# A change to a kernel

A Trainium2 kernel in raw Bass. Each change is traced through the code before it is run; then its result is given, and at the end why.

## The inputs

From the reference program:

~~~python
kernel_name = 'mk_gnn_preln_d4_gnn_r32_772ee2'
~~~

The reference program's inputs, by name, type and shape:

~~~text
x: float32 [3125, 96]
src: int32 [53125]
dst: int32 [53125]
edge_attr_4: float32 [53125, 4]
L0_gnn_W_in: float32 [96, 96]
L0_gnn_b_in: float32 [96]
L0_gnn_gcn_W: float32 [3, 96, 96]
L0_gnn_gcn_b: float32 [3, 96]
L0_gnn_W_out: float32 [96, 96]
L0_gnn_b_out: float32 [96]
L1_gnn_W_node: float32 [96, 96]
L1_gnn_b_node: float32 [96]
L1_gnn_g_node: float32 [96]
L1_gnn_beta_node: float32 [96]
L1_gnn_W_edge: float32 [4, 96]
L1_gnn_b_edge: float32 [96]
L1_gnn_g_edge: float32 [96]
L1_gnn_beta_edge: float32 [96]
L1_gnn_W_msg: float32 [288, 96]
L1_gnn_b_msg: float32 [96]
L1_gnn_g_msg: float32 [96]
L1_gnn_beta_msg: float32 [96]
L2_gnn_W: float32 [96, 96]
L2_gnn_att_src: float32 [96]
L2_gnn_att_dst: float32 [96]
L2_gnn_bias: float32 [96]
L3_gnn_Wl: float32 [96, 96]
L3_gnn_bl: float32 [96]
L3_gnn_Wr: float32 [96, 96]
L3_gnn_gamma: float32 [96]
L3_gnn_beta: float32 [96]
~~~

## The kernel

This version passes the check below. Parts that the changes do not touch are left out, as marked.

~~~python
import concourse.bass as bass
import numpy as np
from concourse import mybir
from contextlib import ExitStack
DT = mybir.dt
ALU = mybir.AluOpType
ACT = mybir.ActivationFunctionType
AX = mybir.AxisListType
N, E, D, DE = 3125, 53125, 96, 4
P = 125
B = N // P
T = E // P
W = 10
NWIN = -(-N // W)
NPAD = NWIN * W
U = 8
S = -(-(T + NWIN - 1) // U) * U
RING = 4
AHEAD = 3
SPAD = S + AHEAD
RC, RR = 5, T // 5
ROUND = 12582912.0
G = 5
NG = B // G
PB = [(b * 500, min(500, N - b * 500)) for b in range(7)]
DST = PB[-1:] + PB[:-1]
# ... lines 27 to 33 stand in the diff
def build_program(nc, x, dst_tiles, src_tiles, dst_lanes, dst_runs, src_runs, edge_attr_T, weights_T,
                  weights_msg_edge, edge_W, edge_cols, bias_rows, out):
    fp32, fp16, bf16, i32, i16, u32 = DT.float32, DT.float16, DT.bfloat16, DT.int32, DT.int16, DT.uint32
    ctx = ExitStack()
    with ctx:
        def sb(name, shape, dt):
            return ctx.enter_context(nc.sbuf_tensor(name, shape, dt))
        def sem(name):
            return ctx.enter_context(nc.semaphore(name))
        def carver(region):
            at = [0]
            def take(lanes, words):
                piece = region[0:lanes, at[0]:at[0] + words]
                at[0] += words
                assert at[0] <= region.shape[1], at[0]
                return piece
# ... lines 50 to 56 left out
        CT = sb("counts_T", [P, B, NPAD], fp16)
        CT_words = CT[:, :, :].rearrange("p b n -> p (b n)").bitcast(fp32)
        NWORDS = B * NPAD // 2
        CT_own = [CT[:, :, :].rearrange("p b n -> p (b n)")[:, 0:(B - 1) * (NPAD + P)].rearrange("p (b w) -> p b w", b=B - 1)[:, :, 0:P],
                  CT[:, B - 1:B, (B - 1) * P:B * P]]
        SETUP = 12600
        POOL_ZEROS, DVE_ZEROS = 5600, 4400
        X = sb("X", [P, B, D], fp32)
        AR = sb("arena", [128, 9125], fp32)
        ident = sb("ident", [P, P], fp32)
        identb = sb("identb", [P, P], bf16)
        ones = sb("ones", [P, P], fp32)
        iota_w = sb("iota_w", [P, B * W], i16)
        WT = sb("weights", [D + 1, 8, D], fp32)
        ROWS = sb("node_row_params", [P, 4, D], fp32)
# ... lines 72 to 74 left out
        lnm = sb("lnm", [P, B], fp32)
# ... lines 76 to 82 left out
        take = carver(CT_words[:, NWORDS - SETUP:NWORDS])
# ... lines 84 to 94 left out
        take = carver(AR)
# ... lines 96 to 110 left out
        take = carver(below_words)
# ... lines 112 to 114 left out
        iota_n = X[:, :, :].rearrange("p b c -> p (b c)").bitcast(i16)[:, 0:3126]
        take = carver(AR)
        ea = take(DE + 1, 2 * G * P).rearrange("p (s w) -> p s w", s=2)
        RE = take(D, 2 * G * P).rearrange("p (s w) -> p s w", s=2)
        squares = take(P, G * P)
        SO, Dr = (take(P, 2 * G * D).rearrange("p (s k c) -> p s k c", s=2, k=G) for _ in range(2))
# ... lines 121 to 128 left out
        src_idx = take(P, 4 * G).bitcast(i32).rearrange("p (s k) -> p s k", s=4)
        turn = take(1, 1)
        msq = same[:, 0:D]
        dst_sb = QB[:, :, :, :].rearrange("p s k c -> p (s k c)")[:, 0:T].bitcast(i32)
        tail_hot = [AR[0:P, w:w + P] for w in [*range(2400, 2400 + 4 * P, P), *range(3605, 3605 + 11 * P, P),
                                               *range(5150, 5150 + 10 * P, P)]]
# ... lines 135 to 149 stand in the diff
        dst_first = sb("dst_first", [P, 1], i32)
        H = AR[0:P, 0:2400].rearrange("p (b c) -> p b c", c=D)
        SPL = AR[0:P, 2400:4800].bitcast(fp16).rearrange("p (s b c) -> p s b c", s=2, c=D)
        take = carver(AR[:, 4800:6000])
        top_spread = take(P, P)
        maxima = take(P, len(PB))
        top, half_scale, unscale = take(P, 1), take(P, 1), take(P, 1)
        dinv_unscaled = take(P, B)
        Y = AR[0:P, 2400:4800].rearrange("p (b c) -> p b c", c=D)
        TB = AR[0:D + 1, 6000:9125]
        TMP = [AR[0:P, 6000 + n0:6000 + n0 + nn // P * D].rearrange("p (b c) -> p b c", c=D) for n0, nn in PB]
        PS = ctx.enter_context(nc.psum_tensor("PS", [128, 4096], fp32))
        PT = [PS[:, 1024 * k:1024 * k + 640].rearrange("p (k c) -> p k c", c=128) for k in range(2)]
        PO = [PS[:, 2048 + 1024 * k:2048 + 1024 * k + 640].rearrange("p (k c) -> p k c", c=128) for k in range(2)]
        psR = [PS[0:P, 1024 * k:1024 * k + 640].rearrange("p (k c) -> p k c", c=128)[:, :, 0:D] for k in (1, 2)]
# ... lines 165 to 180 stand in the diff
        attr_ones, ld_attr, sq_read, sq_total = sem("attr_ones"), sem("ld_attr"), sem("sq_read"), sem("sq_total")
        ea_ones, stat_pre, feat_free, stat_sums = sem("ea_ones"), sem("stat_pre"), sem("feat_free"), sem("stat_sums")
        edge_shift, edge_const, edge_const_psum, ld_e = sem("edge_shift"), sem("edge_const"), sem("edge_const_psum"), sem("ld_e")
        ld_ea = [sem(f"ld_ea{k}") for k in range(2)]
        ld_idx = [sem(f"ld_idx{k}") for k in range(4)]
        ld_d = [sem(f"ld_d{k}") for k in range(2)]
        st_s = [sem(f"st_s{k}") for k in range(2)]
        rows_here = [sem(f"rows_here{k}") for k in range(4)]
        pq_ready, p_stored, q_stored, q_first, d_scattered = (
            sem("pq_ready"), sem("p_stored"), sem("q_stored"), sem("q_first"), sem("d_scattered"))
        pre_psum, pre_relu, src_in, z_ready, q_step, s_step, y_done, sq_done, sq_summed, rpart_psum = (
            sem("pre_psum"), sem("pre_relu"), sem("src_in"), sem("z_ready"), sem("q_step"), sem("s_step"), sem("y_done"),
            sem("sq_done"), sem("sq_summed"), sem("rpart_psum"))
        last_idx, last_here, tails_hot, lanes_iota = sem("last_idx"), sem("last_here"), sem("tails_hot"), sem("lanes_iota")
        ld_dst, ld_last, node_part_done, layer_done = sem("ld_dst"), sem("ld_last"), sem("node_part_done"), sem("layer_done")
        def reach(eng, s, v):
            if not isinstance(v, int) or v > 0:
                eng.wait_ge(s, v)
        def chunks(eng, body):
            for c in range(5):
                body(0, c)
            with eng.Fori(0, (NCH - 9) // 4) as it:
                for c in range(5, 9):
                    body(it, c)
            for c in range(5, 9):
                body((NCH - 9) // 4, c)
        def ring(it, c, n):
# ... lines 208 to 222 stand in the diff
        step_rows, step_cols, tile_tables, step_tables, step_tables_used = (
            sem("step_rows"), sem("step_cols"), sem("tile_tables"), sem("step_tables"), sem("step_tables_used"))
        runs_below, runs_below_sum, run_rows_known, runs_counted = (
            sem("runs_below"), sem("runs_below_sum"), sem("run_rows_known"), sem("runs_counted"))
        run_rows_here = [sem(f"run_rows_here{k}") for k in range(2)]
        left_dist, left_hot = sem("left_dist"), sem("left_hot")
        onehots, step_counts, counts_added = sem("onehots"), sem("step_counts"), sem("counts_added")
        h_ready, hT_psum, hT_sbuf = sem("h_ready"), sem("hT_psum"), sem("hT_sbuf")
        prod_psum, prod_used = sem("prod_psum"), sem("prod_used")
        top_ready = sem("top_ready")
        split_ready, agg_psum, agg_sbuf = sem("split_ready"), sem("agg_psum"), sem("agg_sbuf")
        var_ready, std_ready = sem("var_ready"), sem("std_ready")
        y_ready, bn_sum = sem("y_ready"), sem("bn_sum")
        tb_ones = sem("tb_ones")
        out_ready, stored = sem("out_ready"), sem("stored")
        block = ctx.enter_context(nc.Block())
        @block.sync
        def _(sp):
# ... lines 241 to 244 left out
            with nc.allow_non_contiguous_dma(reason="the last dst of each run"):
# ... lines 246 to 250 left out
            sp.dma_start(X[:, :, :], x.rearrange("(b p) c -> p b c", p=P)).then_inc(ld_x, 16)
            for k, row in enumerate((11, 12, 13, 4)):
                sp.dma_start(ROWS[:, k, :], bias_rows[row:row + 1, :].to_broadcast([P, D])).then_inc(ld_p, 16)
# ... lines 254 to 257 left out
            def load_attr(i):
                sp.dma_start(attr[0:DE, :], edge_attr_T[:, bass.ds(i * (G * P), G * P)]).then_inc(ld_attr, 16)
                sp.dma_start(F_runs[:, bass.ds(i * G, G), :], zeros.rearrange("p (k c) -> p k c", k=G)).then_inc(d_zero, 16)
# ... lines 261 to 268 left out
            for k in range(4):
                sp.dma_start(ROWS[:, k, :], bias_rows[14 + k:15 + k, :].to_broadcast([P, D])).then_inc(ld_p, 16)
# ... lines 271 to 275 left out
            def load_idx(it, c):
                slot, used = ring(it, c, 4)
                reach(sp, rows_here[slot], used * (16 * G))
                sp.dma_start(src_idx[:, slot, :], src_runs[:, bass.ds((it * 4 + c) * G, G)]).then_inc(ld_idx[slot], 16)
# ... lines 280 to 286 left out
            def load_attr_and_dst(it, c):
                slot, i = c % 2, it * 4 + c
                reach(sp, pre_psum, i - 1)
                sp.dma_start(ea[0:DE, slot, :], edge_attr_T[:, bass.ds(i * (G * P), G * P)]).then_inc(ld_ea[slot], 16)
# ... lines 291 to 295 left out
                sp.dma_start(Dr[:, slot, :, :], F_runs[:, bass.ds(i * G, G), :]).then_inc(ld_d[slot], 16)
            def store(it, c):
                i = it * 4 + c
                sp.wait_ge(s_step, i * G + G)
                sp.dma_start(S_runs[:, bass.ds(i * G, G), :], SO[:, c % 2, :, :]).then_inc(st_s[c % 2], 16)
# ... lines 301 to 312 left out
            for k, row in enumerate((18, 19, 20, 9)):
                sp.dma_start(ROWS[:, k, :], bias_rows[row:row + 1, :].to_broadcast([P, D])).then_inc(ld_p, 16)
            sp.wait_ge(layer_done, 3)
            for k in range(2):
                sp.dma_start(ROWS[:, k, :], bias_rows[21 + k:22 + k, :].to_broadcast([P, D])).then_inc(ld_p, 16)
# ... lines 318 to 323 left out
        def _(pool):
# ... lines 325 to 329 left out
            pool.memset(ident[:, :], 0.0).then_inc(pool_consts, 1)
            pool.memset(ones[:, :], 1.0).then_inc(pool_consts, 1)
# ... lines 332 to 336 left out
            pool.tensor_copy(identb[:, :], ident[:, :]).then_inc(pool_consts, 1)
# ... lines 338 to 341 left out
            for q in range(2):
                for b in range(B):
# ... lines 344 to 346 left out
                    pool.indirect_dma_start(out=run_ring[:, n % 2, :], out_offset=None, in_=dst_runs,
                                            in_offset=bass.IndirectOffsetOnAxis(ap=row_of[:, q, b:b + 1].bitcast(u32), axis=0)
# ... lines 349 to 351 left out
            for b in range(B):
                pool.indirect_dma_start(out=F_dram, out_offset=bass.IndirectOffsetOnAxis(ap=row_of[:, 0, b:b + 1].bitcast(u32), axis=0),
# ... lines 354 to 357 left out
            pool.indirect_dma_start(out=QB[:, 0, 0, :], out_offset=None, in_=Q_dram,
                                    in_offset=bass.IndirectOffsetOnAxis(ap=dst_first[:, :].bitcast(u32), axis=0)).then_inc(q_first, 16)
            pool.wait_ge(p_stored, 16)
            pool.wait_ge(pq_ready, 3)
            def gathers(it, c):
                (slot, used), i = ring(it, c, 4), it * 4 + c
                pool.wait_ge(ld_idx[slot], used * 16 + 16)
                reach(pool, s_step, (i - 3) * G)
                reach(pool, sq_done, i - 3)
                reach(pool, turns, i)
                pool.tensor_tensor(turn, node_id[0:1, 0:1], node_id[0:1, 0:1], ALU.add).then_inc(turns, 1)
                for k in range(G):
                    pool.indirect_dma_start(out=Z[:, slot, k, :], out_offset=None, in_=P_dram,
                                            in_offset=bass.IndirectOffsetOnAxis(ap=src_idx[:, slot, k:k + 1].bitcast(u32), axis=0)
                                            ).then_inc(rows_here[slot], 16)
            chunks(pool, gathers)
            pool.wait_ge(sq_summed, NCH)
            pool.iota(iota_f, pattern=[[1, P]], base=0, channel_multiplier=0,
                      allow_small_or_imprecise_dtypes=True).then_inc(lanes_iota, 1)
            for k in range(2):
                pool.wait_ge(st_s[k], 16 * (NCH // 2 + (k == 0)))
            pool.wait_ge(last_idx, 1)
            for b in range(B):
# ... lines 381 to 391 stand in the diff
            def link(ins):
                chain[0] += 1
                ins.then_inc(dve_chain, 1)
                dve.wait_ge(dve_chain, chain[0])
            def floor_div(out, in_, d):
                link(dve.tensor_scalar(out, in_, 1.0 / d, 0.5 / d - 0.5, ALU.mult, ALU.add))
                link(dve.tensor_scalar(out, out, ROUND, ROUND, ALU.add, ALU.subtract))
# ... lines 399 to 402 left out
            link(dve.tensor_tensor(r_d, r_w1, r_w0, ALU.subtract))
# ... lines 404 to 406 left out
            link(dve.tensor_tensor(r_o, r_cum, r_d, ALU.subtract))
# ... lines 408 to 410 left out
            dve.tensor_tensor(r_v, r_w0, r_o, ALU.subtract).then_inc(step_rows, 1)
# ... lines 412 to 434 left out
            HALF = S // 2
# ... lines 436 to 454 left out
            dve.engine_nop().then_inc(feat_free, 1)
            dve.wait_ge(counts_zero, 4)
            def onehot(slot, n):
                dve.tensor_scalar(onehotR[:, slot, :], iota_w[:, :], keyR[:, bass.ds(n, 1)], None, ALU.is_equal).then_inc(onehots, 1)
            for n in range(AHEAD):
                onehot(n, n)
            dve.engine_nop().then_inc(counts_added, RING)
            def count_adds(first, steps):
                _, win = nc.values_load_multi_w_load_instructions(
# ... lines 464 to 487 left out
            def over_blocks(v, nb=B):
                return v.unsqueeze(2).to_broadcast([P, nb, D])
            def over_nodes(v, nb=B):
                return v.to_broadcast([P, nb, D])
# ... lines 492 to 519 left out
            def blocks_of(k):
                n0, nn = PB[k]
# ... lines 522 to 526 left out
            def find_scale():
                link(dve.tensor_reduce(top, maxima, AX.X, ALU.max))
                dve.tensor_scalar(top_spread, ones[:, :], top, None, ALU.mult).then_inc(top_ready, 1)
                dve.wait_ge(prod_psum, n_prod[0] + 1)
                dve.tensor_reduce(top, PO[n_prod[0] % 2][0:P, 0, 0:P], AX.X, ALU.max).then_inc(prod_used, 1)
# ... lines 532 to 568 left out
            dve.tensor_tensor(tcol[:, D:D + 1], s_(1), s_(5), ALU.subtract).then_inc(edge_const, 1)
# ... lines 570 to 583 left out
            for l in range(3):
# ... lines 585 to 588 left out
                def conv(k, bl, nb, ps):
                    dve.tensor_tensor(TMP[k], ps, over_blocks(dinv_unscaled[:, bl], nb), ALU.mult).then_inc(prod_used, 1)
# ... lines 591 to 600 left out
            def to_x(bl, ps, g):
                dve.tensor_tensor(X[:, bl, :], ps, X[:, bl, :], ALU.add).then_inc(prod_used, 1)
# ... lines 603 to 605 left out
            dve.engine_nop().then_inc(layer_done, 1)
# ... lines 607 to 610 left out
            def sum_nodes(v, row):
                dve.tensor_reduce(row, v.rearrange("p b c -> p c b"), AX.X, ALU.add).then_inc(y_ready, 1)
                n_bn[0] += 1
                dve.wait_ge(bn_sum, n_bn[0])
            def batch_norm(v, square, gamma, beta, use, then=None):
# ... lines 616 to 621 left out
                dve.tensor_scalar(scale, PS[0:P, 0:D].unsqueeze(1), 1.0 / N, BN_EPS, ALU.mult, ALU.add).then_inc(var_ready, 1)
# ... lines 623 to 642 left out
            dve.tensor_copy(row_of[:, 1, :], lnm[:, :]).then_inc(last_idx, 1)
# ... lines 644 to 651 left out
            dve.engine_nop().then_inc(pq_ready, 1)
            products(copy_to(Y))
            dve.engine_nop().then_inc(pq_ready, 1)
            dve.wait_ge(p_stored, 16)
            products(relu_to_y)
            dve.engine_nop().then_inc(pq_ready, 1)
# ... lines 658 to 663 left out
            dve.engine_nop().then_inc(node_part_done, 1)
            def step_q(it, c, k):
                slot, i = c % 2, it * 4 + c
# ... lines 667 to 693 left out
            def edge_step(it, c):
                (slot, used), i, z = ring(it, c, 4), it * 4 + c, Z[:, c % 4, :, :]
                dve.wait_ge(rpart_psum, i + 1)
                dve.wait_ge(rows_here[slot], used * (16 * G) + 16 * G)
# ... lines 698 to 715 left out
            dve.tensor_reduce(scale, msg_sq.rearrange("p (k c) -> p c k", k=G), AX.X, ALU.add).then_inc(sq_read, 1)
# ... lines 717 to 728 left out
            link(dve.tensor_tensor(H, H, over_blocks(valid[:, :]), ALU.mult))
# ... lines 730 to 732 left out
            link(dve.tensor_copy(mean, PS[0:P, 0:D]))
            link(dve.tensor_scalar(bn_rows[:, :, :], bn_rows[:, :, :], 1.0 / E, None, ALU.mult))
            link(dve.tensor_tensor(msq, mean, mean, ALU.mult))
            link(dve.tensor_tensor(scale, scale, msq, ALU.subtract))
            dve.tensor_scalar(scale, scale, 0.0, BN_EPS, ALU.max, ALU.add).then_inc(var_ready, 1)
            rsqrt(scale)
            link(dve.tensor_tensor(scale, scale, ROWS[:, 2, :], ALU.mult))
            link(dve.tensor_tensor(msq, mean, scale, ALU.mult))
            link(dve.tensor_tensor(mean, ROWS[:, 3, :], msq, ALU.subtract))
            link(dve.tensor_tensor(H, H, over_nodes(bn_rows[:, 1:2, :]), ALU.mult))
            link(dve.tensor_tensor(X[:, :, :], X[:, :, :], H, ALU.add))
            link(dve.tensor_tensor(H, over_blocks(deg[:, :]), over_nodes(bn_rows[:, 0:1, :]), ALU.mult))
            link(dve.tensor_tensor(X[:, :, :], X[:, :, :], H, ALU.add))
            dve.engine_nop().then_inc(layer_done, 1)
# ... lines 747 to 749 left out
            for k in range(2):
                link(dve.tensor_tensor(W3[:, :], WT[0:D, 0, :], ROWS[0:D, k, :], ALU.mult))
                link(dve.tensor_reduce(ecols[:, k:k + 1], W3[:, :], AX.X, ALU.add))
            dve.engine_nop().then_inc(att_w, 1)
            def to_hs(bl, ps, g):
                logit_parts = PO[n_prod[0] % 2][0:P, :, D:D + 2]
                for k, col in enumerate((a_src, a_dst)):
                    dve.tensor_copy(col[:, bl], logit_parts[:, :, k:k + 1].rearrange("p b o -> p (b o)"))
                dve.tensor_copy(HS[:, bl, 0:D], ps).then_inc(prod_used, 1)
            products(to_hs)
            link(dve.memset(HS[:, :, D:D + 1], 1.0))
# ... lines 761 to 846 stand in the diff
            dve.engine_nop().then_inc(layer_done, 1)
            layer_norm(signal=False)
            split(LN_SCALE, False)
            dve.engine_nop().then_inc(h_ready, 1)
            link(dve.tensor_scalar(lnm[:, :], deg[:, :], 1.0, LN_SCALE, ALU.max, ALU.mult))
            link(dve.reciprocal(lnm[:, :], lnm[:, :]))
            def own_part(bl, ps, g):
                dve.tensor_tensor(H[:, bl, :], ps, over_nodes(ROWS[:, 3:4, :], G), ALU.add).then_inc(prod_used, 1)
            products(own_part)
            def mean_part(k, bl, nb, ps):
                dve.tensor_tensor(TMP[k], ps, over_blocks(lnm[:, bl], nb), ALU.mult).then_inc(prod_used, 1)
# ... lines 858 to 861 left out
            batch_norm(H, Y, ROWS[:, 0:1, :], ROWS[:, 1:2, :],
                       use=lambda bl: dve.scalar_tensor_tensor(X[:, bl, :], H[:, bl, :], 0.0, X[:, bl, :], ALU.max, ALU.add
                                                               ).then_inc(out_ready, 1))
        @block.tensor
        def _(pe):
            pe.wait_ge(step_rows, 1)
            pe.wait_ge(pool_consts, 9)
            for k, r in enumerate((5, 6, 7)):
                for c in range(RC):
                    last = pe.matmul(PS[0:RR, k * RC + c:k * RC + c + 1], rows[:, r, c * RR:(c + 1) * RR], ones[0:1, 0:1],
                                     start=True, stop=True)
            last.then_inc(step_cols, 1)
            pe.wait_ge(tile_tables, 1)
            HALF = S // 2
            for h in range(2):
                for q in range(4):
                    for c in range(RC):
                        last = pe.matmul(PS[0:P, (4 * h + q) * 512:(4 * h + q) * 512 + HALF], tq[:, q, c, :],
                                         sel[:, c, h * HALF:(h + 1) * HALF], start=(c == 0), stop=(c == RC - 1))
            last.then_inc(step_tables, 1)
            pe.wait_ge(runs_below, 1)
            pe.wait_ge(step_tables_used, 1)
            for q in range(2):
                for b in range(B):
                    last = pe.matmul(PS[0:P, q * B + b:q * B + b + 1], below[:, q, b * P:(b + 1) * P], ones_b, start=True, stop=True)
            last.then_inc(runs_below_sum, 1)
# ... lines 888 to 897 left out
            with pe.Fori(0, stats) as it:
                for j in range(U):
# ... lines 900 to 903 left out
                    if j < G:
                        last = pe.matmul(psF[:, j, :], eW[:, :], attr[:, j * P:(j + 1) * P], start=True, stop=True)
                    if j == G - 1:
                        last.then_inc(stat_pre, 1)
# ... lines 908 to 912 left out
            def transposes(grouped=False):
                pe.wait_ge(prod_used, n_prod[0]) if n_prod[0] else None
                for g in range(NG):
# ... lines 916 to 920 left out
                    for k in range(G):
                        last = pe.transpose(PT[n_t[0] % 2][0:D, k, 0:P], H[:, g * G + k, :], ident[:, :])
                    last.then_inc(hT_psum, 1)
                    n_t[0] += 1
                pe.wait_ge(hT_sbuf, n_t[0])
            def products(w, rows_in, more=None):
                for g in range(NG):
                    if n_prod[0] >= 2:
                        pe.wait_ge(prod_used, n_prod[0] - 1)
                    for k in range(G):
                        n0 = (g * G + k) * P
                        last = pe.matmul(PO[n_prod[0] % 2][0:P, k, 0:D], TB[0:rows_in, n0:n0 + P], WT[0:rows_in, w, :],
                                         start=True, stop=True)
                        if more is not None:
                            last = pe.matmul(PO[n_prod[0] % 2][0:P, k, D:D + 2], TB[0:D, n0:n0 + P], more, start=True, stop=True)
                    last.then_inc(prod_psum, 1)
                    n_prod[0] += 1
            def edge_sums(w):
                done = len(PB) * n_agg[0]
                n_agg[0] += 1
                def src_block(k, b, first=False, final=False):
                    n0, nn = PB[k]
                    for s in range(2):
                        last = pe.matmul(PS[0:D, 512 * (k % 4):512 * (k % 4) + nn],
# ... lines 945 to 948 left out
                def product(k):
                    n0, nn = PB[k]
                    pe.wait_ge(agg_sbuf, done + k + 1)
                    reach(pe, prod_used, n_prod[0] - 1)
                    for c in range(nn // P):
                        last = pe.matmul(PO[n_prod[0] % 2][0:P, c, 0:D], TB[0:D, n0 + c * P:n0 + (c + 1) * P], WT[0:D, w, :],
                                         start=True, stop=True)
                    last.then_inc(prod_psum, 1)
# ... lines 957 to 977 left out
            pe.matmul(PS[0:D + 1, 0:D], tcol, W3[:, :], start=True, stop=True).then_inc(edge_const_psum, 1)
# ... lines 979 to 981 left out
            for l in range(3):
                pe.wait_ge(top_ready, l + 1)
                reach(pe, prod_used, n_prod[0] - 1)
                pe.matmul(PO[n_prod[0] % 2][0:P, 0, 0:P], top_spread, ident[:, :], start=True, stop=True).then_inc(prod_psum, 1)
# ... lines 986 to 995 left out
            def sums_over_lanes(*rows):
                for r in rows:
                    n_bn[0] += 1
                    pe.wait_ge(y_ready, n_bn[0])
                    pe.matmul(PS[0:P, 0:D], ones[:, :], bn_rows[:, r, :], start=True, stop=True).then_inc(bn_sum, 1)
            sums_over_lanes(0, 1)
            pe.wait_ge(prod_used, n_prod[0])
            def pre(it, c):
                (slot, used), i = ring(it, c, 2), it * 4 + c
                pe.wait_ge(ld_ea[slot], used * 16 + 16)
                reach(pe, pre_relu, i)
                for k in range(G):
                    last = pe.matmul(psE[:, k, :], eW[:, :], ea[:, slot, k * P:(k + 1) * P], start=True, stop=True)
                last.then_inc(pre_psum, 1)
            def edge_step(it, c):
                i = it * 4 + c
                pe.wait_ge(pre_relu, i + 1)
                reach(pe, src_in, i - 1)
                for k in range(G):
                    last = pe.matmul(psR[c % 2][:, k, :], RE[:, c % 2, k * P:(k + 1) * P], W3[:, :], start=True, stop=True)
                last.then_inc(rpart_psum, 1)
# ... lines 1017 to 1021 left out
            pe.matmul(msg_sq, ones[:, :], sq_acc, start=True, stop=True).then_inc(sq_total, 1)
            pe.wait_ge(s_step, T)
            pe.wait_ge(sq_read, 1)
            for g in range(NG):
# ... lines 1026 to 1028 left out
                for k in range(G):
                    last = pe.matmul(PO[n_prod[0] % 2][0:P, k, 0:D], tail_hot[g * G + k], SO[:, 0, G - 1, :], start=True, stop=True)
                last.then_inc(prod_psum, 1)
                n_prod[0] += 1
            sums_over_lanes(0)
            transposes(grouped=True)
            pe.wait_ge(ld_w, 208)
            pe.wait_ge(att_w, 1)
            products(0, D, more=ecols[:, 0:2])
# ... lines 1038 to 1078 stand in the diff
            sums_over_lanes(0, 1)
        @block.scalar
        def _(act):
            n_t, n_prod, n_agg, n_var = [0], [0], [0], [0]
            def root(v):
                n_var[0] += 1
                act.wait_ge(var_ready, n_var[0])
                act.activation(v, v, ACT.Sqrt).then_inc(std_ready, 1)
            def transposes():
                if n_prod[0]:
                    act.wait_ge(prod_psum, n_prod[0])
                for g in range(NG):
                    act.wait_ge(hT_psum, n_t[0] + 1)
                    act.activation(TB[0:D, g * G * P:(g + 1) * G * P].rearrange("p (k n) -> p k n", k=G),
                                   PT[n_t[0] % 2][0:D, :, 0:P], ACT.Copy).then_inc(hT_sbuf, 1)
                    n_t[0] += 1
            def ones_row():
                act.activation(TB[D:D + 1, :], ones[D:D + 1, 0:1].to_broadcast([1, N]), ACT.Copy).then_inc(tb_ones, 1)
            def agg_out():
                for k, (n0, nn) in enumerate(PB):
                    act.wait_ge(agg_psum, n_agg[0] + 1)
                    act.activation(TB[0:D, n0:n0 + nn], PS[0:D, 512 * (k % 4):512 * (k % 4) + nn], ACT.Copy).then_inc(agg_sbuf, 1)
                    n_agg[0] += 1
            def left_onehots(it, h):
                reach(act, left_hot, it * 2 + (h - 1))
                js = range(4 * h, 4 * h + 4 - h)
                for j in js:
                    act.activation(dist[:, j, :], iota_w[:, 0:P], ACT.Abs, bias=keyL[:, bass.ds(it * U + j, 1)],
                                   scale=-1.0).then_inc(left_dist, 1)
                act.wait_ge(left_dist, it * (U - 1) + js[-1] + 1)
                reach(act, step_counts, it * U + 4 * (h - 1))
                act.activation(onehotL[:, js[0]:js[-1] + 1, :], dist[:, js[0]:js[-1] + 1, :], ACT.Relu,
                               bias=ones[:, 0:1], scale=-1.0).then_inc(left_hot, 1)
            def count_row(it, r):
                act.wait_ge(run_rows_here[r], it * 16 + 16)
                act.activation(run_ring[:, r, :], run_ring[:, r, :], ACT.Sign, bias=node_edge[:, bass.ds(it * 2 + r, 1)],
                               scale=-1.0, accum_out=counted[:, bass.ds(it * 2 + r, 1)]).then_inc(runs_counted, 1)
            act.wait_ge(run_rows_known, 1)
            act.activation(CT_words[:, NWORDS - SETUP + POOL_ZEROS:NWORDS - DVE_ZEROS],
                           ones[0:P, 0:1].to_broadcast([P, SETUP - POOL_ZEROS - DVE_ZEROS]), ACT.Copy, scale=0.0).then_inc(counts_zero, 1)
            act.wait_ge(runs_below_sum, 1)
            def feature_sum(i):
                act.wait_ge(stat_pre, i + 1)
                reach(act, stat_sums, i)
                act.activation(feat.rearrange("p (k n) -> p k n", k=G), psF, ACT.Relu,
                               accum_out=esum[:, 0, bass.ds(i, 1)]).then_inc(feat_free, 1)
            def feature_squares(i):
                act.wait_ge(feat_free, i + 2)
                if isinstance(i, int):
                    act.activation(ecols[:, 2:3], esum[:, 0, 0:1], ACT.Copy, scale=-1.0 / (G * P)).then_inc(edge_shift, 1)
                    act.wait_ge(edge_shift, 1)
                act.activation(feat_sq, feat, ACT.Square, bias=ecols[:, 2:3],
                               accum_out=esum[:, 1, bass.ds(i, 1)]).then_inc(stat_sums, 1)
# ... lines 1132 to 1168 left out
            def features(it, c):
                i = it * 4 + c
                act.wait_ge(pre_psum, i + 1)
                reach(act, rpart_psum, i - 1)
                if isinstance(i, int) and i == 1:
                    act.wait_ge(node_part_done, 1)
                act.activation(RE[:, c % 2, :].rearrange("p (k n) -> p k n", k=G), psE, ACT.Relu).then_inc(pre_relu, 1)
            def edge_step(it, c):
# ... lines 1177 to 1180 left out
                act.activation(y, y, ACT.Relu).then_inc(y_done, 1)
                act.wait_ge(y_done, i + 1)
                reach(act, sq_summed, i)
                act.activation(Y2, y, ACT.Square).then_inc(sq_done, 1)
            features(0, 0)
            chunks(act, edge_step)
            root(bn_rows[:, 1, :])
            n_prod[0] += NG
# ... lines 1189 to 1223 stand in the diff
            n_prod[0] += NG
            agg_out()
            n_prod[0] += len(PB)
            root(bn_rows[:, 1:2, :])
def layout(i):
    def c(a):
# ... lines 1230 to 1232 left out
    weights = [i["L0_gnn_W_in"].T, *(i[gcn + "W"][k].T for k in range(3)), i["L0_gnn_W_out"].T, i["L1_gnn_W_node"],
               i["L1_gnn_W_msg"][0:D], i["L1_gnn_W_msg"][D:2 * D], i["L2_gnn_W"], i["L3_gnn_Wr"].T, i["L3_gnn_Wl"].T]
    rows = [i["L0_gnn_b_in"], zeros, zeros, zeros, i["L0_gnn_b_out"], i["L1_gnn_b_node"], zeros, i["L1_gnn_b_msg"],
            zeros, i["L3_gnn_bl"], zeros, *i[gcn + "b"],
            *(i["L1_gnn_" + k] for k in ("g_node", "beta_node", "g_msg", "beta_msg")),
            *(i["L2_gnn_" + k] for k in ("att_src", "att_dst", "bias")), i["L3_gnn_gamma"], i["L3_gnn_beta"]]
    return dict(x=c(i["x"]), dst_tiles=c(i["dst"].reshape(T, P)), src_tiles=c(i["src"].reshape(T, P)),
# ... lines 1240 to 1242 left out
                weights_T=c(np.stack(weights)), weights_msg_edge=c(i["L1_gnn_W_msg"][2 * D:]),
# ... lines 1244 to 1255 left out
~~~

## The check

Each version is built for the chip and then run in the instruction-level simulator with its race detector on. The run must end, and the outputs must be finite and agree with the reference within bounds. A version can fail by a data race, a semaphore race, a deadlock, NaN or inf, wrong values, a read of memory that it has not written, or a refusal by the build. The simulator fills memory that was never written with NaN and refuses most reads of bytes that still belong to an earlier tile.

## Change 1, to the kernel above

~~~diff
--- before.py
+++ after.py
@@ -27,7 +27,11 @@
 NCH = T // G
 LN_EPS = 1e-5
 BN_EPS = 1e-5
-LOGIT_BOUND = 40.0
+WEIGHT_BOUND = 1.0e30
+STEPS = [(k, i) for k in range(len(DST)) for i in range(B)]
+LEAD = 8
+SLOTS = 6
+ESLOTS = 3
 NEG_SLOPE, SOFTMAX_EPS = 0.2, 1e-16
 EXPONENT = 0x7F800000
 LN_SCALE = 4096.0
@@ -135,15 +139,15 @@
         TAILS = AR[0:P, 6450:8850].rearrange("p (b c) -> p b c", c=D)
         take = carver(AR)
         HS = take(P, B * (D + 1)).rearrange("p (b c) -> p b c", b=B)
-        acc = take(P, 2 * 500).rearrange("p (s n) -> p s n", s=2)
-        att = take(P, 5 * 500).rearrange("p (s n) -> p s n", s=5)
-        bend = take(P, 2 * 500).rearrange("p (s n) -> p s n", s=2)
-        diag = take(P, 2 * 4 * P).rearrange("p (r c n) -> p r c n", r=2, c=4)
+        acc = take(P, 500)
+        att = take(P, SLOTS * 500).rearrange("p (s n) -> p s n", s=SLOTS)
+        dst_rows = take(P, 4 * 500).rearrange("p (s r n) -> p s r n", s=2, r=2)
         OX = take(P, 4 * D).rearrange("p (c d) -> p c d", c=4)
-        a_src_bend, a_src_key = take(P, B), take(P, B)
+        outF = take(D + 1, 500)
+        a_src_abs, a_src_lin, a_src_key = take(P, B), take(P, B), take(P, B)
         ends = take(P, 2)
         span, inv_span = take(P, 1), take(P, 1)
-        cmax, cm, dst_bend = (take(P, B) for _ in range(3))
+        cmax, dst_lin, dst_abs = (take(P, B) for _ in range(3))
         deg = sb("deg", [P, B], fp32)
         valid = sb("valid", [P, B], fp32)
         a_src, a_dst = valid[:, :], dinv[:, :]
@@ -165,16 +169,19 @@
         psE = PT[0][0:D, :, 0:P]
         msg_sq = PS[0:P, 3072:3072 + G * D]
         psF = PS[0:D, 2048:2688].rearrange("p (k c) -> p k c", c=128)[:, :, 0:P]
-        PSA = PS[0:P, 1024:1536].rearrange("p (c n) -> p c n", c=4)
-        att_rows = [[PS[0:P, 512 * (3 + 2 * k + r):512 * (3 + 2 * k + r) + 512] for r in range(2)] for k in range(2)]
-        PSO = [PS[0:P, 512 * k:512 * k + 512].rearrange("p (c n) -> p c n", c=4) for k in range(2)]
+        PSO = [PS[0:D + 1, 512 * k:512 * k + 512] for k in range(2)]
+        EXPS = [PS[0:P, 512 * k:512 * k + 512] for k in range(2, 5)]
+        side = PS[0:P, 2560:3072]
+        lin_row, abs_row = PS[0:P, 3072:3584], PS[0:P, 3584:4096]
+        PSA = lin_row.rearrange("p (c n) -> p c n", c=4)
+        outT = abs_row.rearrange("p (c n) -> p c n", c=4)
         att_w = sem("att_w")
         ends_ready, ends_psum = sem("ends_ready"), sem("ends_psum")
-        att_added, att_bounded = sem("att_added"), sem("att_bounded")
-        max_step, acc_T, diag_ready, row_psum = (
-            sem("max_step"), sem("acc_T"), sem("diag_ready"), sem("row_psum"))
-        att_cols, bend_done, exp_done, w_done, att_psum = (
-            sem("att_cols"), sem("bend_done"), sem("exp_done"), sem("w_done"), sem("att_psum"))
+        att_cols, max_step, acc_T, terms_ready, row_psum, row_sbuf = (
+            sem("att_cols"), sem("max_step"), sem("acc_T"), sem("terms_ready"), sem("row_psum"), sem("row_sbuf"))
+        abs_done, att_added, exp_done, w_done, att_psum = (
+            sem("abs_done"), sem("att_added"), sem("exp_done"), sem("w_done"), sem("att_psum"))
+        out_sbuf, out_T, out_read = sem("out_sbuf"), sem("out_T"), sem("out_read")
         turns = sem("turns")
         ox_ready, tanh_done = sem("ox_ready"), sem("tanh_done")
         d_zero, zeros_set = sem("d_zero"), sem("zeros_set")
@@ -208,15 +215,6 @@
             return c % n, it * (4 // n) + c // n
         def before(it, c, end=NCH):
             return not isinstance(it, int) or 4 * it + c < end
-        def src_blocks(eng, body, last=True):
-            for i in range(5):
-                body(i, i)
-            with eng.Fori(0, (B - 5) // 10 - (not last)) as it:
-                for j in range(5, 15):
-                    body(it * 10 + j, j % 10)
-            if not last:
-                for i in range(B - 10, B - 1):
-                    body(i, i % 10)
         ld_edges, ld_rows, ld_w, ld_x, ld_p = sem("ld_edges"), sem("ld_rows"), sem("ld_w"), sem("ld_x"), sem("ld_p")
         pool_consts, counts_zero = sem("pool_consts"), sem("counts_zero")
         dve_chain = sem("dve_chain")
@@ -381,11 +379,13 @@
                 pool.indirect_dma_start(out=H[:, b, :], out_offset=None, in_=S_dram,
                                         in_offset=bass.IndirectOffsetOnAxis(ap=row_of[:, 1, b:b + 1].bitcast(u32), axis=0)
                                         ).then_inc(last_here, 16)
-            for k, (n0, nn) in enumerate(DST):
-                def add_bend(i, c):
-                    pool.wait_ge(bend_done, i + (B * k + 1))
-                    pool.tensor_tensor(att[:, c % 5, 0:nn], att[:, c % 5, 0:nn], bend[:, c % 2, 0:nn], ALU.add).then_inc(att_added, 1)
-                src_blocks(pool, add_bend)
+            for j, (k, i) in enumerate(STEPS):
+                nn = DST[k][1]
+                v = att[:, j % SLOTS, 0:nn]
+                if i == 0:
+                    pool.wait_ge(row_sbuf, 2 * k + 2)
+                pool.wait_ge(abs_done, j + 1)
+                pool.tensor_tensor(v, v, dst_rows[:, k % 2, 0, 0:nn], ALU.add).then_inc(att_added, 1)
         @block.vector
         def _(dve):
             chain = [0]
@@ -761,86 +761,76 @@
             link(dve.tensor_reduce(ends[:, 0:1], a_src, AX.X, ALU.max))
             link(dve.tensor_reduce(ends[:, 1:2], a_src, AX.X, ALU.min))
             link(dve.tensor_scalar(ends[:, 1:2], ends[:, 1:2], -1.0, None, ALU.mult))
-            for r in range(2):
-                dve.tensor_scalar(diag[:, 0, r, :], ident[:, :], ends[:, r:r + 1], None, ALU.mult).then_inc(ends_ready, 1)
-            link(dve.tensor_scalar(a_src_bend, a_src, NEG_SLOPE - 1.0, None, ALU.mult))
+            dve.engine_nop().then_inc(ends_ready, 1)
+            link(dve.tensor_scalar(a_src_abs, a_src, 0.5 - 0.5 * NEG_SLOPE, None, ALU.mult))
+            link(dve.tensor_scalar(a_src_lin, a_src, 0.5 + 0.5 * NEG_SLOPE, None, ALU.mult))
+            link(dve.tensor_scalar(dst_abs, a_dst, 0.5 - 0.5 * NEG_SLOPE, None, ALU.mult))
             dve.wait_ge(ends_psum, 1)
-            link(dve.tensor_reduce(ends, att_rows[0][0][:, 0:2 * P].rearrange("p (r n) -> p r n", r=2), AX.X, ALU.max))
+            link(dve.tensor_reduce(ends, lin_row[:, 0:2 * P].rearrange("p (r n) -> p r n", r=2), AX.X, ALU.max))
             link(dve.tensor_tensor(span, ends[:, 0:1], ends[:, 1:2], ALU.add))
             link(dve.tensor_scalar(span, span, 4.0, 1.0e-30, ALU.mult, ALU.max))
             link(dve.reciprocal(inv_span, span))
             link(dve.tensor_scalar(a_src_key, a_src, ends[:, 1:2], inv_span, ALU.add, ALU.mult))
             dve.tensor_scalar(a_src_key, a_src_key, 0.5, None, ALU.add).then_inc(att_cols, 1)
             dve.wait_ge(att_cols, 1)
-            def greatest(k, i, c):
-                (n0, nn), side = DST[k], acc[:, k % 2, 0:DST[k][1]].unsqueeze(1)
-                counts, key = CT[:, bass.ds(i, 1), n0:n0 + nn], a_src_key[:, bass.ds(i, 1)]
-                if isinstance(i, int) and i == 0:
-                    reach(dve, acc_T, k - 1)
-                    dve.tensor_scalar(side, counts, key, None, ALU.min).then_inc(max_step, 1)
-                else:
-                    dve.wait_ge(max_step, i + B * k)
-                    dve.scalar_tensor_tensor(side, counts, key, side, ALU.min, ALU.max).then_inc(max_step, 1)
+            def greatest(j):
+                k, i = STEPS[j]
+                n0, nn = DST[k]
+                counts, key = CT[:, i, n0:n0 + nn], a_src_key[:, i:i + 1]
+                if i == 0:
+                    dve.tensor_scalar(side[:, 0:nn], counts, key, None, ALU.min).then_inc(max_step, 1)
+                    return
+                if i == B - 1:
+                    reach(dve, acc_T, k)
+                dve.wait_ge(max_step, j)
+                dve.scalar_tensor_tensor(acc[:, 0:nn] if i == B - 1 else side[:, 0:nn], counts, key, side[:, 0:nn],
+                                         ALU.min, ALU.max).then_inc(max_step, 1)
             def dst_terms(k):
                 n0, nn = DST[k]
                 nc_, bl = nn // P, slice(n0 // P, (n0 + nn) // P)
-                top = cmax[:, 0:nc_]
-                def diagonals(r, col):
-                    for c in range(nc_):
-                        dve.tensor_scalar(diag[:, r, c, :], ident[:, :], col[:, c:c + 1], None, ALU.mult).then_inc(diag_ready, 1)
-                link(dve.tensor_scalar(dst_bend[:, 0:nc_], a_dst[:, bl], NEG_SLOPE - 1.0, None, ALU.mult))
-                reach(dve, row_psum, 2 * k)
-                diagonals(1, dst_bend)
+                top = cmax[:, bl]
                 dve.wait_ge(acc_T, k + 1)
                 link(dve.tensor_reduce(top, PSA[:, 0:nc_, 0:P], AX.X, ALU.max))
                 link(dve.tensor_scalar(top, top, 0.5, span, ALU.subtract, ALU.mult))
                 link(dve.scalar_tensor_tensor(top, top, ends[:, 1:2], a_dst[:, bl], ALU.subtract, ALU.add))
                 link(dve.scalar_tensor_tensor(top, top, NEG_SLOPE, top, ALU.mult, ALU.max))
-                link(dve.tensor_tensor(cm[:, 0:nc_], a_dst[:, bl], top, ALU.subtract))
-                diagonals(0, cm)
-            def step_of(k):
+                dve.scalar_tensor_tensor(dst_lin[:, bl], a_dst[:, bl], 0.5 + 0.5 * NEG_SLOPE, top, ALU.mult, ALU.subtract
+                                         ).then_inc(terms_ready, 1)
+            def weights(j):
+                k, i = STEPS[j]
                 n0, nn = DST[k]
-                def bounded(i, c):
-                    v = att[:, c % 5, 0:nn]
-                    dve.wait_ge(att_added, i + (B * k + 1))
-                    dve.tensor_scalar(v, v, LOGIT_BOUND, None, ALU.min).then_inc(att_bounded, 1)
-                def weights(i, c):
-                    w = att[:, c % 5, 0:nn].unsqueeze(1)
-                    dve.wait_ge(exp_done, i + (B * k + 1))
-                    dve.tensor_tensor(w, w, CT[:, bass.ds(i, 1), n0:n0 + nn], ALU.mult).then_inc(w_done, 1)
-                def step(i, c):
-                    if k + 1 < len(DST):
-                        greatest(k + 1, i, c)
-                    if not isinstance(i, int) or i >= 3:
-                        weights(i - 3, c - 3)
-                    if not isinstance(i, int) or i >= 1:
-                        bounded(i - 1, c - 1)
-                return step, weights, bounded
+                dve.wait_ge(exp_done, j + 1)
+                dve.scalar_tensor_tensor(att[:, j % SLOTS, 0:nn], EXPS[j % ESLOTS][:, 0:nn], WEIGHT_BOUND, CT[:, i, n0:n0 + nn],
+                                         ALU.min, ALU.mult).then_inc(w_done, 1)
+            def normalized(k):
+                nc_ = DST[k][1] // P
+                dve.wait_ge(out_T, k + 1)
+                link(dve.tensor_scalar(lnm[:, 0:nc_], outT[:, 0:nc_, D:D + 1].rearrange("p k o -> p (k o)"), SOFTMAX_EPS, None, ALU.add))
+                link(dve.reciprocal(lnm[:, 0:nc_], lnm[:, 0:nc_]))
+                dve.tensor_tensor(OX[:, 0:nc_, :], outT[:, 0:nc_, 0:D], over_blocks(lnm[:, 0:nc_], nc_), ALU.mult).then_inc(out_read, 1)
+                dve.wait_ge(out_read, k + 1)
+                dve.tensor_tensor(OX[:, 0:nc_, :], OX[:, 0:nc_, :], over_nodes(ROWS[:, 2:3, :], nc_), ALU.add).then_inc(ox_ready, 1)
             def add_attention(k):
                 n0, nn = DST[k]
                 bl = slice(n0 // P, (n0 + nn) // P)
                 dve.wait_ge(tanh_done, k + 1)
                 link(dve.tensor_tensor(X[:, bl, :], X[:, bl, :], OX[:, 0:nn // P, :], ALU.add))
-            src_blocks(dve, lambda i, c: greatest(0, i, c))
+            for j in range(B):
+                greatest(j)
             dst_terms(0)
-            for k, (n0, nn) in enumerate(DST):
-                nc_, bl = nn // P, slice(n0 // P, (n0 + nn) // P)
-                step, weights, bounded = step_of(k)
-                src_blocks(dve, step)
-                weights(B - 3, B - 3)
-                bounded(B - 1, B - 1)
-                if k + 1 < len(DST):
+            for j in range(B, B + LEAD):
+                greatest(j)
+            for j, (k, i) in enumerate(STEPS):
+                if j + B + LEAD < len(STEPS):
+                    greatest(j + B + LEAD)
+                weights(j)
+                if i == B - LEAD + 1 and k + 1 < len(DST):
                     dst_terms(k + 1)
-                for i in range(B - 2, B):
-                    weights(i, i)
-                if k:
+                if k and i == 10:
+                    normalized(k - 1)
+                if k and i == 14:
                     add_attention(k - 1)
-                dve.wait_ge(att_psum, B * (k + 1))
-                sums = PSO[k % 2]
-                link(dve.tensor_scalar(lnm[:, 0:nc_], sums[:, 0:nc_, D:D + 1].rearrange("p k o -> p (k o)"), SOFTMAX_EPS, None, ALU.add))
-                link(dve.reciprocal(lnm[:, 0:nc_], lnm[:, 0:nc_]))
-                link(dve.tensor_tensor(OX[:, 0:nc_, :], sums[:, 0:nc_, 0:D], over_blocks(lnm[:, 0:nc_], nc_), ALU.mult))
-                dve.tensor_tensor(OX[:, 0:nc_, :], OX[:, 0:nc_, :], over_nodes(ROWS[:, 2:3, :], nc_), ALU.add).then_inc(ox_ready, 1)
+            normalized(len(DST) - 1)
             add_attention(len(DST) - 1)
             for own in CT_own:
                 link(dve.tensor_tensor(own, own, identb[:, :].unsqueeze(1).to_broadcast([P, own.shape[1], P]), ALU.subtract))
@@ -1038,41 +1028,47 @@
             pe.wait_ge(prod_used, n_prod[0])
             def transposed_max(k):
                 pe.wait_ge(max_step, B * (k + 1))
+                reach(pe, row_sbuf, 2 * k)
                 for c in range(DST[k][1] // P):
-                    last = pe.transpose(PSA[:, c, 0:P], acc[:, k % 2, c * P:(c + 1) * P], ident[:, :])
+                    last = pe.transpose(PSA[:, c, 0:P], acc[:, c * P:(c + 1) * P], ident[:, :])
                 last.then_inc(acc_T, 1)
-            def dst_rows(k):
-                nn, before_k = DST[k][1], sum(n for _, n in DST[:k]) // P
-                for n, r in enumerate((1, 0)):
-                    pe.wait_ge(diag_ready, 2 * before_k + (n + 1) * nn // P)
-                    pe.matmul(att_rows[k % 2][r][:, 0:nn], ones[:, :], diag[:, r, 0:nn // P, :].rearrange("p c n -> p (c n)"),
-                              start=True, stop=True).then_inc(row_psum, 1)
-            pe.wait_ge(ends_ready, 2)
-            pe.matmul(att_rows[0][0][:, 0:2 * P], ones[:, :], diag[:, 0, 0:2, :].rearrange("p c n -> p (c n)"),
-                      start=True, stop=True).then_inc(ends_psum, 1)
+            def over_lanes(out, col):
+                return pe.matmul(out, col.to_broadcast([P, P]), ident[:, :], start=True, stop=True)
+            def dst_terms_rows(k):
+                n0, nn = DST[k]
+                reach(pe, out_read, k - 1)
+                pe.wait_ge(terms_ready, k + 1)
+                for row, col in ((abs_row, dst_abs), (lin_row, dst_lin)):
+                    for c in range(nn // P):
+                        last = over_lanes(row[:, c * P:(c + 1) * P], col[:, n0 // P + c:n0 // P + c + 1])
+                    last.then_inc(row_psum, 1)
+            def out_transposed(k):
+                pe.wait_ge(out_sbuf, k + 1)
+                reach(pe, row_sbuf, 2 * min(k + 2, len(DST)))
+                for c in range(DST[k][1] // P):
+                    last = pe.transpose(outT[:, c, 0:D + 1], outF[:, c * P:(c + 1) * P], ident[0:D + 1, 0:D + 1])
+                last.then_inc(out_T, 1)
+            pe.wait_ge(ends_ready, 1)
+            for r in range(2):
+                last = over_lanes(lin_row[:, r * P:(r + 1) * P], ends[:, r:r + 1])
+            last.then_inc(ends_psum, 1)
             transposed_max(0)
-            dst_rows(0)
-            for k, (n0, nn) in enumerate(DST):
-                nc_ = nn // P
-                reach(pe, ox_ready, k - 1)
-                def weighted(i, slot):
-                    if isinstance(i, int) and k + 1 < len(DST):
-                        if i == B - 3:
-                            transposed_max(k + 1)
-                        if i == B - 2:
-                            dst_rows(k + 1)
-                    pe.wait_ge(w_done, i + (B * k + 1))
-                    for c in range(nc_):
-                        last = pe.matmul(PSO[k % 2][:, c, 0:D + 1], att[:, slot % 5, c * P:(c + 1) * P],
-                                         HS[:, bass.ds(i, 1), :].rearrange("p o c -> p (o c)"),
-                                         start=isinstance(i, int) and i + c == 0, stop=False)
-                    last.then_inc(att_psum, 1)
-                src_blocks(pe, weighted, last=False)
-                pe.wait_ge(w_done, B * (k + 1))
-                for c in range(nc_):
-                    last = pe.matmul(PSO[k % 2][:, c, 0:D + 1], att[:, (B - 1) % 5, c * P:(c + 1) * P], HS[:, B - 1, :],
-                                     start=False, stop=c == nc_ - 1)
-                last.then_inc(att_psum, 1)
+            dst_terms_rows(0)
+            for j, (k, i) in enumerate(STEPS):
+                nn = DST[k][1]
+                if i == 0:
+                    reach(pe, out_sbuf, k - 1)
+                pe.wait_ge(w_done, j + 1)
+                pe.matmul(PSO[k % 2][:, 0:nn], HS[:, i, :], att[:, j % SLOTS, 0:nn], start=i == 0, stop=i == B - 1
+                          ).then_inc(att_psum, 1)
+                if k and i == 6:
+                    out_transposed(k - 1)
+                if k + 1 < len(DST):
+                    if i == B - LEAD - 1:
+                        transposed_max(k + 1)
+                    if i == B - LEAD + 1:
+                        dst_terms_rows(k + 1)
+            out_transposed(len(DST) - 1)
             transposes()
             products(1, D)
             edge_sums(2)
@@ -1189,35 +1185,51 @@
             root(lnv[:, :])
             transposes()
             n_prod[0] += NG
-            def step_of(k):
+            def rows_to_sbuf(k):
                 nn = DST[k][1]
-                def exponent(i, c):
-                    act.wait_ge(att_bounded, i + (B * k + 1))
-                    act.activation(att[:, c % 5, 0:nn], att[:, c % 5, 0:nn], ACT.Exp).then_inc(exp_done, 1)
-                def step(i, c):
-                    if isinstance(i, int) and i == 0:
-                        act.wait_ge(row_psum, 2 * k + 2)
-                    reach(act, att_psum, i + (B * k - 4))
-                    act.activation(att[:, c % 5, 0:nn], att_rows[k % 2][0][:, 0:nn], ACT.Identity, bias=a_src[:, bass.ds(i, 1)])
-                    reach(act, att_added, i + (B * k - 1))
-                    act.activation(bend[:, c % 2, 0:nn], att_rows[k % 2][1][:, 0:nn], ACT.Relu,
-                                   bias=a_src_bend[:, bass.ds(i, 1)]).then_inc(bend_done, 1)
-                    if not isinstance(i, int) or i >= 2:
-                        exponent(i - 2, c - 2)
-                return step, exponent
+                reach(act, att_added, B * (k - 1))
+                for n, (r, row) in enumerate(((1, abs_row), (0, lin_row))):
+                    act.wait_ge(row_psum, 2 * k + n + 1)
+                    act.activation(dst_rows[:, k % 2, r, 0:nn], row[:, 0:nn], ACT.Copy).then_inc(row_sbuf, 1)
+            def magnitudes(j):
+                k, i = STEPS[j]
+                nn = DST[k][1]
+                if i == 0:
+                    act.wait_ge(row_sbuf, 2 * k + 2)
+                reach(act, att_psum, j + 1 - SLOTS)
+                act.activation(att[:, j % SLOTS, 0:nn], dst_rows[:, k % 2, 1, 0:nn], ACT.Abs, bias=a_src_abs[:, i:i + 1]
+                               ).then_inc(abs_done, 1)
+            def exponent(j):
+                k, i = STEPS[j]
+                nn = DST[k][1]
+                act.wait_ge(att_added, j + 1)
+                reach(act, w_done, j + 1 - ESLOTS)
+                act.activation(EXPS[j % ESLOTS][:, 0:nn], att[:, j % SLOTS, 0:nn], ACT.Exp, bias=a_src_lin[:, i:i + 1]
+                               ).then_inc(exp_done, 1)
+            def out_to_sbuf(k):
+                nn = DST[k][1]
+                act.wait_ge(att_psum, B * (k + 1))
+                reach(act, out_T, k)
+                act.activation(outF[:, 0:nn], PSO[k % 2][:, 0:nn], ACT.Copy).then_inc(out_sbuf, 1)
             def tanh_of(k):
                 act.wait_ge(ox_ready, k + 1)
                 ox = OX[:, 0:DST[k][1] // P, :]
                 act.activation(ox, ox, ACT.Tanh).then_inc(tanh_done, 1)
             act.wait_ge(att_cols, 1)
-            for k, (n0, nn) in enumerate(DST):
-                nc_ = nn // P
-                step, exponent = step_of(k)
-                src_blocks(act, step)
-                for i in range(B - 2, B):
-                    exponent(i, i)
-                if k:
+            rows_to_sbuf(0)
+            magnitudes(0)
+            magnitudes(1)
+            for j, (k, i) in enumerate(STEPS):
+                if j + 2 < len(STEPS):
+                    if i == B - 2:
+                        rows_to_sbuf(k + 1)
+                    magnitudes(j + 2)
+                exponent(j)
+                if k and i == 7:
+                    out_to_sbuf(k - 1)
+                if k and i == 13:
                     tanh_of(k - 1)
+            out_to_sbuf(len(DST) - 1)
             tanh_of(len(DST) - 1)
             root(lnv[:, :])
             transposes()
~~~

### Trace

1. The hunks in order.
- Constants: `LOGIT_BOUND` goes; `WEIGHT_BOUND`, `STEPS` (7·25 = 175 pairs), `LEAD=8`, `SLOTS=6`, `ESLOTS=3` come.
- Arena: one `acc`, six `att` slots, `dst_rows`, `outF`, `a_src_abs/lin`, `dst_lin/abs`; `bend`, `diag`, `cm` go.
- PSUM: `PSO` banks 0-1, `EXPS` 2-4, `side` 5, `lin_row`/`PSA` 6, `abs_row`/`outT` 7. Six semaphores added, three dropped.
- `src_blocks` goes; loops are unrolled.
- Pool: adds `dst_rows` row 0 to `att`.
- Vector: new `greatest`, `dst_terms`, `weights`, `normalized`.
- Tensor: `over_lanes`, `dst_terms_rows`, transposed product, `out_transposed`.
- Scalar: `rows_to_sbuf`, `magnitudes`, `exponent`, `out_to_sbuf`.

2. Arena sum in words: HS 2425, acc 500 (2925), att 3000 (5925), dst_rows 2000 (7925), OX 384 (8309), outF 500 (8809), three columns 75 (8884), ends 2, span pair 2 (8888), three columns 75 (8963). This is below 9125, so the carver's assert holds. The tail overlaps `TB` from 6000. Does a write there meet a matmul still reading `TB`? Vector writes `ends` only after `products(to_hs)` has consumed every product, and Scalar, Pool and Tensor follow through `att_cols`, `abs_done` and `ends_ready`. Closed.

3. Row broadcast. `pe.matmul(out, col.to_broadcast([P, P]), ident)` gives out[m,n] = sum_p col[p]·ident[p,n] = col[n], the wanted row on every lane. The ends go to columns 0-249 of bank 6, read as two groups of 125. Bank 6 was `PO[1]`, and Tensor waits `prod_used` for all products first. `transposed_max(0)` overwrites it after `max_step` 25, and those steps follow the linked reduce of the ends. Closed.

4. Formula. leaky(s+d) = 0.6(s+d) + 0.4|s+d|. `dst_abs` and `a_src_abs` are 0.4 times, `a_src_lin` is 0.6 times, `dst_lin` is 0.6·d − top. `rows_to_sbuf` puts abs in r=1 and lin in r=0; `magnitudes` reads 1 and Pool reads 0. The exponent is |.| + 0.6d − top + 0.6s, correct. Is the missing 40 bound harmful? An edge has exponent about 0 or less. As arithmetic alone, a non-edge that overflowed to infinity would be cut by `WEIGHT_BOUND` under `ALU.min` before the count 0 multiplies it, so 0·inf is not formed.

5. Maximum. `greatest(j)` for i=0 writes `side` with no wait. For i=1..23 it waits `max_step` j, and i=24 writes `acc` after `acc_T` ≥ k. Two pre-loops cover j=0..32, and the main loop covers j+33 up to 174 (`j + B + LEAD < len(STEPS)`). Each j occurs once and in order. Block k's last step is issued at block k−1, i=16, before `weights`; `transposed_max(k)` sits on Tensor at block k−1, i=16, and waits `max_step` 25(k+1). It needs `row_sbuf` 2k, the previous rows, which were copied before that block began. The wait on `acc_T` ≥ k is met one block earlier. No cycle.

6. Does `greatest(50)` overwrite `side` while `greatest(49)` reads it? Nothing waits between them, only `weights(16)` stands there. The Trainium skill's VectorE page states that the next op does not start until the pipe empties, and warns only that a following read may be stale. This is a write after a read on one in-order engine, so the read is over first. The write before it, step 48, was awaited by step 49. It stays the least guarded access, though the order is the engine's own.

7. `att` slots. `magnitudes(j)` waits `att_psum` ≥ j−5, so the matmul of j−6 has read that slot. Pool waits `abs_done` j+1, Exp waits `att_added` j+1, and `weights` writes after `exp_done` j+1, hence after Exp's read. Tensor waits `w_done` j+1. For j=6: `att_psum` ≥ 1, slot 0. For j=174: ≥ 169, slot 0, prior user 168. Closed.

8. `EXPS`. Exp j waits `w_done` ≥ j−2, so weights j−3 have left that bank. At j=3 bank 2 waits for `w_done` 1. Scalar and Vector never share one of banks 2-4. Vector's product takes one PSUM input and the fp16 counts from SBUF, within the one-PSUM-input rule. The output is fp32. `side` is read with SBUF counts, also one PSUM input, and only Vector touches bank 5.

9. Banks 6 and 7. `transposed_max(k)` writes bank 6 after `row_sbuf` 2k. Vector reads `PSA`, then signals `terms_ready` k+1 through linked operations, and only then are `lin_row` and `abs_row` written. Scalar reads abs at `row_psum` 2k+1, lin at 2k+2. For `outT`: `out_transposed(k)` waits `row_sbuf` 2·min(k+2,7), so rows k+1 have left bank 7. `dst_terms_rows(k)` waits `out_read` ≥ k−1, and that increment is on the last read of `outT`. k=0 in block 1: `row_sbuf` 4. k=6 at the end: 14. No two engines meet.

10. `dst_rows` is double-buffered. `rows_to_sbuf(k)` waits `att_added` ≥ 25(k−1), which ends both Pool's and Scalar's reads of block k−2. It is called at i=23 before magnitude 25(k+1); for k=6, j+2=175 fails the guard, so there is no index 7. Pool and Scalar both wait `row_sbuf` 2k+2. Closed.

11. Output. `PSO[k%2]` is [97, nn] in one bank, HS stationary [125,97], moving 500 columns at most. It starts at i=0 and stops at i=24. Reuse waits `out_sbuf` ≥ k−1, the copy of k−2. `outF` is rewritten after `out_T` ≥ k. The transpose of [97,125] with `ident[0:97,0:97]` gives [125,97]; column 96 is the weight sum. `normalized` waits `out_read` k+1 before adding the bias in place, and `add_attention` waits tanh and is linked before OX is rewritten.

12. Cycle search in a middle block k. Tensor after i=6 waits for `out_sbuf` k, given by Scalar after `exponent(7)`. That needs relative weights 0-4 and, for magnitude 9, matmuls 0-3, all before the stall. Vector at i=10 needs `out_T` k, now available. Scalar's tanh at i=13 needs `ox_ready` from i=10, for which Vector needs `exponent(10)` only. Vector at i=14 needs tanh, placed before `exponent(14)`. Vector at i=18 needs `transposed_max` from Tensor's i=16. Scalar at i=23 needs rows from Tensor's i=18, which waits `terms_ready` and `out_read` k. The tail runs out_to_sbuf(6), out_transposed(6), normalized(6), tanh(6). No cycle.

13. After the loop, `layer_norm` and the split follow `add_attention(6)`, which lies behind every matmul, copy and Pool addition, so reuse of HS, `att` and `TB` is ordered. `h_ready` lies after it as well. Whether left-out lines still name `src_blocks` or `LOGIT_BOUND` cannot be seen; no printed line does.

14. No fault was found. The riskiest new access is the unwaited overwrite of `side` at i=0, closed by Vector's in-order execution; next is the shared bank 7, closed by `reach(pe, row_sbuf, 2 * min(k + 2, len(DST)))` and `reach(pe, out_read, k - 1)`. The forecast is that the version passes.

Verdict before the run: it passes the check (chance of passing: 84 in 100).

### Result

The version failed with a data race.

~~~text
RaceCondition: Single-core race (core 0)
WRITE(PS) without proper synchronization with prior op READ(PS) which is DVE instruction #3220, but this WRITE is only synchronized with DVE instructions through #3218.
Prior Instruction I-3541 : DVE TensorScalarPtr wait:S[max_step]>=49 out=[dt.float32@arena_set+2425:[[9125, 125], [1, 500]]] in=[dt.float16@counts_T_set+75120:[[78250, 125], [1, 500]], dt.float32@arena_set+8883:[[9125, 125], [1, 1]], dt.float32@PS_set+2560:[[4096, 125], [1, 500]]] op0=AluOpType.min reverse0=False op1=AluOpType.max reverse1=False apply_transpose=False is_tensor_scalar_addr=False is_scalar_tensor_tensor=True is_tensor_tensor_scan=False negate_second_output=False  update:S[max_step]++1
Current Instruction I-3544 : DVE TensorScalarPtr out=[dt.float32@PS_set+2560:[[4096, 125], [1, 500]]] in=[dt.float16@counts_T_set+500:[[78250, 125], [1, 500]], dt.float32@arena_set+8859:[[9125, 125], [1, 1]]] op0=AluOpType.min reverse0=False op1=AluOpType.bypass reverse1=False apply_transpose=False is_tensor_scalar_addr=False is_scalar_tensor_tensor=False is_tensor_tensor_scan=False negate_second_output=False  update:S[max_step]++1
~~~

## Why change 1 failed

Another version passed the same check. Against the failing version:

~~~diff
--- before.py
+++ after.py
@@ -777,12 +777,12 @@
                 k, i = STEPS[j]
                 n0, nn = DST[k]
                 counts, key = CT[:, i, n0:n0 + nn], a_src_key[:, i:i + 1]
+                reach(dve, max_step, j)
                 if i == 0:
                     dve.tensor_scalar(side[:, 0:nn], counts, key, None, ALU.min).then_inc(max_step, 1)
                     return
                 if i == B - 1:
                     reach(dve, acc_T, k)
-                dve.wait_ge(max_step, j)
                 dve.scalar_tensor_tensor(acc[:, 0:nn] if i == B - 1 else side[:, 0:nn], counts, key, side[:, 0:nn],
                                          ALU.min, ALU.max).then_inc(max_step, 1)
             def dst_terms(k):
~~~

The rule comes from the message. The checker wants a wait or an explicit drain even between two Vector instructions when the later one overwrites what the earlier one reads.

I-3541 is `greatest(49)` (wait 49, `acc` at word 2425, key at 8883). It reads `side` at PS+2560. I-3544 is `greatest(50)`, block 2, i = 0, key at 8859. It writes the same 500 words and returns before `dve.wait_ge(max_step, j)`. The main loop issues step 49 at j = 16, then `weights(16)`, then step 50. `weights(16)` waits only for `exp_done`. Vector's last wait on its own work was therefore 49, which covers step 48, likely #3218. Step 49 is #3220.

The same pair at 24/25 is covered because `dst_terms(0)` stands between: its wait on `acc_T` follows `max_step` 25. The passing kernel alternated `acc[:, k % 2, ...]` and waited `reach(dve, acc_T, k - 1)` at i = 0.

`reach(dve, max_step, j)` placed ahead of the branch makes step 50 wait for 50, a real completion order. The deleted wait is the same one moved up.

Chip: not run. The Trainium skill calls the Vector queue strict FIFO and measures stale reads after writes. Harm looks unlikely with `weights(16)` between.

The trace in hindsight. Step 6 found the exact pair, `greatest(49)` and `greatest(50)` on `side`, and dismissed it; step 14 repeated the dismissal with "closed by Vector's in-order execution". It assumed that engine order satisfies the race detector.

It also leaned on the drain sentence of the Trainium skill's VectorE page and said that the page warns only of stale reads. The page adds that a next op that is not held starts earlier, so the sentence does not show that the earlier read is over.

The printed code gave a warning: before this change, reuse of a side at i = 0 was ordered by `reach(dve, acc_T, k - 1)`, and every neighbouring dependence on Vector uses `link` or an explicit wait. Step 5 had already noted that i = 0 writes `side` "with no wait". Tracing the last awaited value of `max_step` at step 50 gives 49, one short.

The arena sum in step 2 holds: the message's offsets 2425, 8859 and 8883 agree with it. No second fault was named.

To carry over. When a double buffer becomes a single scratch region, find the last own-engine semaphore value awaited before the first write of each new round. This checker does not accept same-engine order between two Vector compute instructions as cover for an overwrite after a read.
